# A change to a kernel

A Trainium2 kernel in Tile for eight cores. Each change is traced through the code before it is run; then its result is given, and at the end why.

## The inputs

From the reference program:

~~~python
kernel_name = 'mk_macaron_d1_jaxref_r8_d86179'
~~~

The reference program's inputs, by name, type and shape, before any split over the cores:

~~~text
L0_attn_x: bfloat16 [2, 1024, 128]
L0_attn_W_kv_down: bfloat16 [128, 128]
L0_attn_W_k_up: bfloat16 [128, 128]
L0_attn_W_v_up: bfloat16 [128, 128]
L0_attn_W_q: bfloat16 [128, 128]
L0_attn_W_q_rope: bfloat16 [128, 32]
L0_attn_W_k_rope: bfloat16 [128, 32]
L0_attn_W_o: bfloat16 [128, 128]
L0_ffn_gate_weight: bfloat16 [32, 128]
L0_ffn_gate_up_proj: bfloat16 [32, 192, 128]
L0_ffn_down_proj: bfloat16 [32, 128, 96]
~~~

## The kernel

This version passes the check below.

~~~python
import numpy as np
import ml_dtypes
import concourse.bass as bass
from concourse import mybir
BF = mybir.dt.bfloat16
F = mybir.dt.float32
I32 = mybir.dt.int32
H = mybir.dt.float16
ACT = mybir.ActivationFunctionType
OP = mybir.AluOpType
AX = mybir.AxisListType
GROUPS = [list(range(8))]
P = 128
SCALE = 1.0 / float(np.sqrt(40.0))
BIG = -30000.0
SAFE = 60.0
EPS = 1e-5
def input_shard_spec():
    c = ("core_a", "core_b", "hbm")
    return {"L0_ffn_gate_up_proj": (c, None, None), "L0_ffn_down_proj": (c, None, None)}
def _tables():
    inv = 1.0 / 10000.0 ** (np.arange(0, 32, 2, dtype=np.float32) / 32)
    fr = np.outer(np.arange(1024, dtype=np.float32), inv)
    cos, sin = np.cos(fr), np.sin(fr)
    pcf = np.zeros((8, P, 264), np.float16)
    pcb = np.zeros((8, P, P), np.float32)
    il = np.arange(16)
    for c in range(8):
        t = 8 * np.arange(P) + c
        pcf[c, :, 0:128] = 1.0
        for base in (32, 96):
            for half in (0, 16):
                pcf[c, base + half:base + half + 16, 0:128] = cos[t].T
                pcf[c, base + half:base + half + 16, 128:256] = sin[t].T
        pcf[c, :, 256:264] = (np.arange(8) < c).astype(np.float32)[None, :]
        for base in (0, 64):
            for cp in range(8):
                for r in range(16):
                    pcb[c, base + r, cp * 16 + r] = 1.0
                    if cp > c:
                        pcb[c, base + 16 + r, cp * 16 + r] = 1.0
    cb = np.zeros((P, 276), np.float32)
    cb[:, 0:128] = np.triu(np.ones((P, P)), 1)
    r = np.arange(P)
    for h in range(4):
        cb[:, 128 + h] = np.where((r // 32) % 2 == 1, 1.0, ((r % 32) // 8 == h).astype(np.float32))
    for base in (0, 64):
        for k in range(16):
            cb[base + k, 132:148] = BIG * (k > il)
            cb[base + 16 + k, 132:148] = BIG * (k == il)
    cb[:, 148:276] = np.repeat(cb[:, 128:132], 32, axis=1)
    bf = ml_dtypes.bfloat16
    return pcf, pcb.astype(bf), cb.astype(bf)
class S:
    pass
def ln(nc, wk, x, xn, epst, mhalf):
    st = wk.tile([P, 6], F, name="ln_st")
    mv = wk.tile([P, 2], F, name="ln_mv")
    rs = wk.tile([P, 1], F, name="ln_rs")
    nc.vector.bn_stats(out=st[:], in_=x)
    nc.vector.bn_aggr(out=mv[:], in_=st[:])
    nc.gpsimd.tensor_scalar(out=rs[:], in0=mv[:, 1:2], scalar1=EPS, scalar2=None, op0=OP.add)
    nc.gpsimd.tensor_tensor(out=rs[:], in0=rs[:], in1=mhalf, op=OP.pow)
    nc.vector.tensor_scalar(out=xn, in0=x, scalar1=mv[:, 0:1], scalar2=rs[:], op0=OP.subtract, op1=OP.mult)
def load(tc, s, ins, cp):
    nc = tc.nc
    pcf_h, pcb_h, cb_h = [nc.inline_tensor(a, name=n) for a, n in zip(_tables(), ("t_pcf", "t_pcb", "t_cb"))]
    s.xb = cp.tile([P, 2, P], BF, name="xb")
    s.cb = cp.tile([P, 276], BF, name="cb")
    s.pcf = cp.tile([P, 264], H, name="pcf")
    s.pcb = cp.tile([P, P], BF, name="pcb")
    s.gw = cp.tile([32, P], BF, name="gw")
    s.wg = cp.tile([P, 2, 3, P], BF, name="wg")
    s.dn = cp.tile([P, 4, 96], BF, name="dn")
    s.wd = cp.tile([P, P], BF, name="wd")
    s.up = cp.tile([P, 288], BF, name="up")
    s.wq = cp.tile([P, P], BF, name="wq")
    s.wqr = cp.tile([P, 32], BF, name="wqr")
    s.wop = cp.tile([P, 4, P], BF, name="wop")
    gu = ins["L0_ffn_gate_up_proj"]
    for g in range(2):
        nc.scalar.dma_start(out=s.wg[:, g, :, :], in_=gu[:, g * 96:(g + 1) * 96, :].rearrange("e (kj s) d -> e kj s d", s=3))
    pid = nc.sync.partition_id()
    nc.sync.dma_start(out=s.xb[:], in_=ins["L0_attn_x"].rearrange("b (i c) d -> i b c d", c=8)[:, :, bass.ds(pid, 1), :])
    s.warm = cp.tile([P, 1], F, name="warm")
    s.cf = cp.tile([P, P], F, name="cf")
    nc.vector.memset(s.warm[:], 0.0)
    s.one = cp.tile([P, P], BF, name="one")
    nc.vector.memset(s.one[:], 1.0)
    nc.scalar.activation(out=s.warm[:], in_=s.warm[:], func=ACT.Silu)
    nc.scalar.dma_start(out=s.gw[:], in_=ins["L0_ffn_gate_weight"][:, :])
    nc.scalar.dma_start(out=s.dn[:], in_=ins["L0_ffn_down_proj"].rearrange("e d f -> d e f"))
    nc.sync.dma_start(out=s.wd[:], in_=ins["L0_attn_W_kv_down"][:, :])
    nc.sync.dma_start(out=s.up[:, 0:128], in_=ins["L0_attn_W_k_up"][:, :])
    nc.sync.dma_start(out=s.up[:, 128:256], in_=ins["L0_attn_W_v_up"][:, :])
    nc.sync.dma_start(out=s.up[:, 256:288], in_=ins["L0_attn_W_k_rope"][:, :])
    nc.sync.dma_start(out=s.pcf[:], in_=pcf_h[bass.ds(pid, 1), :, :].rearrange("o p w -> (o p) w"))
    nc.sync.dma_start(out=s.wq[:], in_=ins["L0_attn_W_q"][:, :])
    nc.sync.dma_start(out=s.wqr[:], in_=ins["L0_attn_W_q_rope"][:, :])
    nc.sync.dma_start(out=s.cb[:], in_=cb_h[:, :])
    nc.sync.dma_start(out=s.pcb[:], in_=pcb_h[bass.ds(pid, 1), :, :].rearrange("o p w -> (o p) w"))
    s.mhalf = cp.tile([P, 1], F, name="mhalf")
    nc.gpsimd.memset(s.mhalf[:], -0.5)
    nc.gpsimd.memset(s.cf[:], 1.0)
    nc.gpsimd.affine_select(out=s.cf[:], in_=s.cf[:], pattern=[[-1, P]], base=0, channel_multiplier=1, compare_op=OP.is_equal, fill=0.0)
    s.idt = cp.tile([P, P], BF, name="idt")
    nc.vector.tensor_copy(out=s.idt[:], in_=s.cf[:])
    s.idb = s.idt[:]
    s.onesb = s.one[:]
    s.ub = s.cb[:, 0:128]
    s.mq = s.cb[:, 128:132]
    s.mrhs = s.cb[:, 132:148]
    s.mqx = s.cb[:, 148:276]
def load_late(tc, ins, s):
    wo = ins["L0_attn_W_o"].rearrange("(g h r) d -> h r g d", h=4, r=8)
    for h in range(4):
        tc.nc.sync.dma_start(out=s.wop[h * 32:h * 32 + 8, :, :], in_=wo[h])
def bcast(tc, dst, src, pat, view=None, stream=None):
    with tc.collective(replica_groups=GROUPS, shared_outs=[dst], sems=1, stream=stream) as cc:
        (recv,) = cc.sems
        n = cc.remote_dma_broadcast_einops(dst if view is None else view, src, remote_sem=recv, repeat=pat)
        cc.wait_inc(recv, n, acquire=[dst])
def route_local(nc, s, wk, ps, xnt32, mask, em, rec):
    pl = ps.tile([P, 32], F, tag="misc", name="pl")
    nc.tensor.matmul(pl[:], lhsT=xnt32, rhs=s.gt[:], start=True, stop=True)
    lg = wk.tile([P, 32], F, name="lg")
    m8 = wk.tile([P, 8], F, name="m8")
    rep = wk.tile([P, 32], F, name="rep")
    sm = wk.tile([P, 1], F, name="sm")
    nc.vector.tensor_copy(out=lg[:], in_=pl[:])
    nc.vector.max(out=m8[:], in_=lg[:])
    nc.vector.match_replace(out=rep[:], in_to_replace=m8[:], in_values=lg[:], imm_value=-3.0e38)
    nc.vector.tensor_tensor(out=mask, in0=rep[:], in1=lg[:], op=OP.not_equal)
    nm = wk.tile([P, 1], F, name="nm")
    th = wk.tile([P, 32], F, name="th")
    td = wk.tile([P, 32], F, name="td")
    nc.vector.tensor_scalar(out=nm[:], in0=m8[:, 0:1], scalar1=-0.5, scalar2=None, op0=OP.mult)
    nc.scalar.activation(out=th[:], in_=lg[:], func=ACT.Tanh, scale=0.5, bias=nm[:])
    nc.vector.tensor_scalar(out=td[:], in0=th[:], scalar1=-1.0, scalar2=1.0, op0=OP.mult, op1=OP.add)
    nc.vector.reciprocal(out=td[:], in_=td[:])
    nc.vector.scalar_tensor_tensor(out=td[:], in0=th[:], scalar=1.0, in1=td[:], op0=OP.add, op1=OP.mult)
    nc.vector.scalar_tensor_tensor(out=em, in0=td[:], scalar=1.0, in1=mask, op0=OP.mult, op1=OP.mult, accum_out=sm[:])
    nc.vector.reciprocal(out=rec, in_=sm[:])
    nc.vector.tensor_scalar(out=rec, in0=rec, scalar1=0.5, scalar2=None, op0=OP.mult)
def route_global(nc, s, wk, ps, mall, b, em, wexp):
    pp = ps.tile([P, 32], F, tag="misc", name="pp")
    seq = [(s.lm[:, r, :], mall(r, b)) for r in range(8)]
    if b:
        seq += [(s.onesb, mall(r, 0)) for r in range(8)]
    for k, (a, m) in enumerate(seq):
        nc.tensor.matmul(pp[:], lhsT=a, rhs=m, start=(k == 0), stop=(k == len(seq) - 1))
    wkx = wk.tile([P, 32, 4], H, name="wkx")
    nc.vector.scalar_tensor_tensor(out=wkx[:], in0=pp[:, :, None].to_broadcast([P, 32, 4]), scalar=127.5, in1=em[:, :, None].to_broadcast([P, 32, 4]), op0=OP.is_lt, op1=OP.mult)
    pe = ps.tile([P, P], F, tag="misc", name="pe")
    nc.tensor.matmul(pe[:], lhsT=wkx[:].rearrange("p e k -> p (e k)"), rhs=s.idb, start=True, stop=True)
    nc.scalar.copy(out=wexp, in_=pe[:])
def chunk_w(s, gu, j):
    return s.wt[:].rearrange("p r f -> p (r f)")[:, bass.ds(gu * 24 + j, P, step=48)]
def general(tc, s, outs):
    nc = tc.nc
    with tc.sbuf_pool(name="g_c", bufs=1) as gp, tc.sbuf_pool(name="g_w", bufs=2) as wk, tc.psum_pool(name="g_ps", bufs=2) as ps:
        xt = gp.tile([P, 2, P], F, name="g_x")
        nc.vector.tensor_copy(out=xt[:], in_=s.xb[:])
        def lnt(b, xnt, xnt32=None):
            xn = wk.tile([P, P], F, name="g_xn")
            ln(nc, wk, xt[:, b, :], xn[:], None, s.mhalf[:])
            pt = ps.tile([P, P], F, tag="misc", name="g_pt")
            nc.tensor.transpose(pt[:], xn[:], s.cf[:])
            nc.scalar.copy(out=xnt, in_=pt[:])
            if xnt32 is not None:
                nc.vector.tensor_copy(out=xnt32, in_=pt[:])
        def moe():
            mask = gp.tile([P, 2, 32], BF, name="g_mask")
            mall = gp.tile([P, 8, 2, 32], BF, name="g_mall")
            em = gp.tile([P, 2, 32], F, name="g_em")
            rec = gp.tile([P, 2], F, name="g_rec")
            xnt = gp.tile([P, 2, P], H, name="g_xnt")
            for b in range(2):
                x32 = wk.tile([P, P], F, name="g_x32")
                lnt(b, xnt[:, b, :], x32[:])
                route_local(nc, s, wk, ps, x32[:], mask[:, b, :], em[:, b, :], rec[:, b:b + 1])
            bcast(tc, mall[:], mask[:], "R p b e -> S p R b e")
            for b in range(2):
                wexp = wk.tile([P, P], H, name="g_wexp")
                route_global(nc, s, wk, ps, lambda r, bb: mall[:, r, bb, :], b, em[:, b, :], wexp[:])
                hw = wk.tile([P, 24, P], BF, name="g_hw")
                for j in range(24):
                    pgu = ps.tile([P, 2, P], F, tag="misc", name="g_pgu")
                    for gu in range(2):
                        nc.tensor.matmul(pgu[:, gu, :], lhsT=chunk_w(s, gu, j), rhs=xnt[:, b, :], start=True, stop=True)
                    sg = wk.tile([P, P], BF, name="g_sg")
                    h = wk.tile([P, P], BF, name="g_h")
                    nc.scalar.activation(out=sg[:], in_=pgu[:, 0, :], func=ACT.Silu)
                    nc.vector.tensor_mul(h[:], pgu[:, 1, :], sg[:])
                    nc.vector.tensor_mul(hw[:, j, :], h[:], wexp[:])
                po = ps.tile([P, P], F, tag="misc", name="g_po")
                for j in range(24):
                    nc.tensor.matmul(po[:], lhsT=hw[:, j, :], rhs=chunk_d(s, j), start=(j == 0), stop=(j == 23))
                nc.vector.scalar_tensor_tensor(out=xt[:, b, :], in0=po[:], scalar=rec[:, b:b + 1], in1=xt[:, b, :], op0=OP.mult, op1=OP.add)
        def attn():
            iv = gp.tile([P, 8, P], F, name="g_iv")
            cv = gp.tile([P, 1], F, name="g_cv")
            nc.gpsimd.iota(iv[:], pattern=[[1, 8], [8, P]], base=0, channel_multiplier=-8, allow_small_or_imprecise_dtypes=True)
            nc.vector.reduce_sum(out=cv[:], in_=s.pcf[:, 256:264], axis=AX.X)
            nc.vector.tensor_scalar(out=iv[:], in0=iv[:], scalar1=cv[:], scalar2=-3.0e37, op0=OP.is_gt, op1=OP.mult)
            kl = gp.tile([P, 2, 2, P], H, name="g_kl")
            ql = gp.tile([P, 2, 2, P], H, name="g_ql")
            vl = gp.tile([P, 2, P], H, name="g_vl")
            ka = gp.tile([P, 8, 2, 2, P], H, name="g_ka")
            va = gp.tile([P, 8, 2, P], H, name="g_va")
            for b in range(2):
                xnt = wk.tile([P, P], H, name="g_xa")
                lnt(b, xnt[:])
                for base, dst in ((0, kl), (3, ql)):
                    pk = ps.tile([P, 3, P], F, tag="misc", name="g_pk")
                    for a in range(3):
                        nc.tensor.matmul(pk[:, a, :], lhsT=s.wkq[:, base + a, :], rhs=xnt[:], start=(a == 0), stop=(a == 2), skip_group_check=True)
                    ms = wk.tile([P, P], F, name="g_ms")
                    nk = wk.tile([P, 2, P], F, name="g_nk")
                    nc.vector.tensor_mul(ms[:], pk[:, 2, :], s.pcf[:, 128:256])
                    nc.vector.tensor_mul(nk[:], pk[:, 0:2, :], s.pcf[:, None, 0:128].to_broadcast([P, 2, P]))
                    nc.vector.tensor_add(dst[:, b], nk[:], ms[:, None, :].to_broadcast([P, 2, P]))
                pv = ps.tile([P, P], F, tag="misc", name="g_pv")
                nc.tensor.matmul(pv[:], lhsT=xnt[:], rhs=s.wv[:], start=True, stop=True)
                nc.scalar.copy(out=vl[:, b, :], in_=pv[:])
            bcast(tc, ka[:].rearrange("p r b a t -> p r (b a t)"), kl[:].rearrange("p b a t -> p (b a t)"), "R p f -> S p R f")
            bcast(tc, va[:].rearrange("p r b t -> p r (b t)"), vl[:].rearrange("p b t -> p (b t)"), "R p f -> S p R f")
            for b in range(2):
                at = wk.tile([P, 16, 32], BF, name="g_at")
                nc.vector.memset(at[:], 0.0)
                for h in range(16):
                    g, h4 = h // 4, h % 4
                    a, r0 = g // 2, (g % 2) * 64
                    qh = wk.tile([P, P], H, name="g_qh")
                    nc.vector.tensor_mul(qh[r0:r0 + 64], ql[r0:r0 + 64, b, a, :], s.mq[r0:r0 + 64, h4:h4 + 1].to_broadcast([64, P]))
                    sc = wk.tile([P, 8, P], F, name="g_sc")
                    for c4 in range(2):
                        pq = ps.tile([P, 4, P], F, tag="misc", name="g_pq")
                        nc.tensor.matmul(pq[:], lhsT=qh[r0:r0 + 64], rhs=ka[r0:r0 + 64, c4 * 4:c4 * 4 + 4, b, a, :], start=True, stop=True)
                        nc.vector.tensor_add(sc[:, c4 * 4:c4 * 4 + 4, :], pq[:], iv[:, c4 * 4:c4 * 4 + 4, :])
                    mx = wk.tile([P, 1], F, name="g_mx")
                    nc.vector.tensor_reduce(out=mx[:], in_=sc[:], axis=AX.XY, op=OP.max)
                    nc.vector.tensor_scalar(out=mx[:], in0=mx[:], scalar1=-1.0, scalar2=None, op0=OP.mult)
                    w = wk.tile([P, 8, P], BF, name="g_w")
                    sm = wk.tile([P, 1], F, name="g_sm")
                    nc.scalar.activation(out=w[:], in_=sc[:], func=ACT.Exp, scale=1.0, bias=mx[:], accum_out=sm[:])
                    pw = ps.tile([P, 8, P], BF, tag="misc", name="g_pw")
                    for c in range(8):
                        nc.tensor.transpose(pw[:, c, :], w[:, c, :], s.idb)
                    wt = wk.tile([P, 8, P], BF, name="g_wt")
                    nc.vector.tensor_copy(out=wt[:], in_=pw[:])
                    po = ps.tile([P, 8], F, tag="misc", name="g_pav")
                    for c in range(8):
                        nc.tensor.matmul(po[:], lhsT=wt[:, c, :], rhs=va[:, c, b, h * 8:h * 8 + 8], start=(c == 0), stop=(c == 7))
                    nc.vector.reciprocal(out=sm[:], in_=sm[:])
                    nc.vector.tensor_scalar(out=at[:, h, 0:8], in0=po[:], scalar1=sm[:], scalar2=None, op0=OP.mult)
                pa = ps.tile([P, 4, P], BF, tag="misc", name="g_pa")
                for g in range(4):
                    nc.tensor.transpose(pa[:, g, :], at[:, 4 * g:4 * g + 4, :].rearrange("p a b -> p (a b)"), s.idb)
                att = wk.tile([P, 4, P], BF, name="g_att")
                nc.vector.tensor_copy(out=att[:], in_=pa[:])
                po2 = ps.tile([P, P], F, tag="misc", name="g_po2")
                for g in range(4):
                    nc.tensor.matmul(po2[:], lhsT=att[:, g, :], rhs=s.wop[:, g, :], start=(g == 0), stop=(g == 3))
                nc.vector.tensor_add(xt[:, b, :], xt[:, b, :], po2[:])
        moe()
        attn()
        moe()
        for b in range(2):
            fb = wk.tile([P, P], BF, name="g_fb")
            fa = gp.tile([P, 8, P], BF, name=f"g_fa{b}")
            nc.vector.tensor_copy(out=fb[:], in_=xt[:, b, :])
            bcast(tc, fa[:], fb[:], "R p d -> S p R d")
            nc.sync.dma_start(out=outs[0][b].rearrange("(i c) d -> i c d", c=8), in_=fa[:])
def route_local(nc, s, wk, ps, xnt32, mask, em, rec):
    softmax, fin = route_mask(nc, s, wk, ps, xnt32, mask)
    softmax()
    for _ in fin(em, rec):
        pass
def route_mask(nc, s, wk, ps, xnt32, mask):
    pl = ps.tile([P, 32], F, tag="misc", name="pl")
    nc.tensor.matmul(pl[:], lhsT=xnt32, rhs=s.gt[:], start=True, stop=True)
    m8 = wk.tile([P, 8], F, name="m8")
    lg = wk.tile([P, 32], F, name="lg")
    rep = wk.tile([P, 32], F, name="rep")
    nc.vector.max(out=m8[:], in_=pl[:])
    nc.vector.tensor_copy(out=lg[:], in_=pl[:])
    nc.vector.match_replace(out=rep[:], in_to_replace=m8[:], in_values=lg[:], imm_value=-3.0e38)
    nc.vector.tensor_tensor(out=mask, in0=rep[:], in1=lg[:], op=OP.not_equal)
    nm = wk.tile([P, 1], F, name="nm")
    th = wk.tile([P, 32], F, name="th")
    nc.vector.tensor_scalar(out=nm[:], in0=m8[:, 0:1], scalar1=-0.5, scalar2=None, op0=OP.mult)
    def softmax():
        nc.scalar.activation(out=th[:], in_=lg[:], func=ACT.Tanh, scale=0.5, bias=nm[:])
    def fin(em, rec):
        td = wk.tile([P, 32], F, name="td")
        sm = wk.tile([P, 1], F, name="sm")
        nc.vector.tensor_scalar(out=td[:], in0=th[:], scalar1=-1.0, scalar2=1.0, op0=OP.mult, op1=OP.add)
        yield
        nc.vector.reciprocal(out=td[:], in_=td[:])
        yield
        nc.vector.scalar_tensor_tensor(out=td[:], in0=th[:], scalar=1.0, in1=td[:], op0=OP.add, op1=OP.mult)
        yield
        nc.vector.scalar_tensor_tensor(out=em, in0=td[:], scalar=1.0, in1=mask, op0=OP.mult, op1=OP.mult, accum_out=sm[:])
        yield
        nc.vector.reciprocal(out=rec, in_=sm[:])
        yield
    return softmax, fin
def route_select(nc, s, wk, mall, b):
    ms = wk.tile([P, 8, 32], BF, name="msel")
    nc.vector.tensor_mul(ms[:], mall(slice(0, 8), b), s.ltx[:])
    return ms
def route_count(nc, s, wk, ps, mall, b, em, ms):
    pp = ps.tile([P, 32], F, tag="misc", name="pp")
    seq = [(s.ub, mall(r, b)) for r in range(8)]
    if b:
        seq += [(s.onesb, mall(r, 0)) for r in range(8)]
    seq += [(s.idb, ms[:, r, :]) for r in range(8)]
    for k, (a, m) in enumerate(seq):
        nc.tensor.matmul(pp[:], lhsT=a, rhs=m, start=(k == 0), stop=(k == len(seq) - 1))
    wkx = wk.tile([P, 32, 4], H, name="wkx")
    nc.vector.scalar_tensor_tensor(out=wkx[:], in0=pp[:, :, None].to_broadcast([P, 32, 4]), scalar=127.5, in1=em[:, :, None].to_broadcast([P, 32, 4]), op0=OP.is_lt, op1=OP.mult)
    return wkx
def route_expand(nc, s, ps, wkx, wexp, copy=None):
    pe = ps.tile([P, P], F, tag="misc", name="pe")
    nc.tensor.matmul(pe[:], lhsT=wkx[:].rearrange("p e k -> p (e k)"), rhs=s.idb, start=True, stop=True)
    (copy or nc.scalar.copy)(out=wexp, in_=pe[:])
def route_global(nc, s, wk, ps, mall, b, em, wexp):
    wkx = route_count(nc, s, wk, ps, mall, b, em, route_select(nc, s, wk, mall, b))
    route_expand(nc, s, ps, wkx, wexp)
def chunk_w(s, gu, j):
    return s.wt[j // 8][:].rearrange("p r f -> p (r f)")[:, bass.ds(gu * 8 + j % 8, P, step=16)]
def chunk_d(s, j):
    return s.dt[:, (j % 8) * 3 + j // 8, :]
def rope_k(nc, wk, cs, n, m, out, eng=None):
    ms = wk.tile([P, P], H, name="ms")
    nk = wk.tile([P, 2, P], H, name="nk")
    eng = eng or nc.vector
    eng.tensor_mul(ms[:], m, cs[:, 1, :])
    eng.tensor_mul(nk[:], n, cs[:, 0:1, :].to_broadcast([P, 2, P]))
    for a in range(2):
        eng.tensor_add(out(a), nk[:, a, :].rearrange("p (kb il) -> p kb il", il=16), ms[:].rearrange("p (kb il) -> p kb il", il=16))
def rope_q(nc, wk, cs, n, m, out, eng):
    mq = wk.tile([P, P], H, name="mq")
    nq = wk.tile([P, 2, P], H, name="nq")
    eng.tensor_mul(mq[:], m, cs[:, 1, :])
    eng.tensor_mul(nq[:], n, cs[:, 0:1, :].to_broadcast([P, 2, P]))
    yield
    eng.tensor_add(out, nq[:], mq[:, None, :].to_broadcast([P, 2, P]))
class Attention:
    def __init__(self, nc, tc, s, cp, wk, ps, cc, b, sems):
        self.nc, self.tc, self.s, self.wk, self.ps, self.cc, self.b = nc, tc, s, wk, ps, cc, b
        self.kl = cp.tile([P, 2, P], H, name=f"kl{b}")
        self.vl = cp.tile([P, P], H, name=f"vl{b}")
        self.ql = cp.tile([P, 2, P], H, name=f"ql{b}")
        self.qgat = cp.tile([P, 2, 4, P], H, name=f"qgat{b}")
        self.qblk = None if b else cp.tile([P, 2, 4, P], H, name=f"qblk{b}")
        self.kall = [cp.tile([P, 8, P], H, name=f"kall{b}{a}") for a in range(2)]
        self.vall = cp.tile([P, 8, P], H, name=f"vall{b}")
        self.vaug = cp.tile([P, 8, 16, 32], H, name=f"vaug{b}")
        self.st = cp.tile([P, 4], F, name=f"st{b}")
        self.ns = 1 if b else 3
        self.sall = cp.tile([P, 8, self.ns], F, name=f"sall{b}")
        self.smx = cp.tile([P, self.ns], F, name=f"smx{b}")
        self.sct = cp.tile([P, 1], F, name=f"sct{b}")
        self.sems = sems
        self.tiles = []
        for a in range(2):
            for kbs in ((0,), (1, 7), (2, 6), (3, 5)):
                self.tiles.append([(kb, a) for kb in kbs])
            if a == 0:
                self.tiles.append([(4, 0), (4, 1)])
        self.av = None
        self.live = {}
    def dsts(self):
        return [t[:] for t in (*self.kall, self.vall, self.sall)]
    def kview(self, a):
        return self.kl[:, a, :].rearrange("p (il kb) -> p kb il", kb=8)
    def send_k(self, a):
        gather(self.cc, self.sems[a], self.kall[a][:], self.kl[:, a, :], "R p f -> S p R f")
    def send_v(self):
        gather(self.cc, self.sems[2], self.vall[:], self.vl[:].rearrange_multi_partition("(kb il) d -> kb il d", il=16), "R kb il d -> S R il kb d",
               view=self.vall[:].rearrange_multi_partition("(r il) kb d -> r il kb d", il=16))
    def norms(self, k, eng):
        return self.norm_sums(self.squares(k, eng))
    def squares(self, k, eng):
        src = (self.kl, self.ql)[k]
        sq = self.wk.tile([P, 2, P], BF, name="sq")
        eng.tensor_mul(sq[:], src[:], src[:])
        return sq
    def norm_sums(self, sq):
        nc = self.nc
        pn = self.ps.tile([P, 2, P], F, tag="av" if self.b else "misc", name="pn", bufs=2)
        nc.tensor.matmul(pn[:], lhsT=self.s.onesb, rhs=sq[:], start=True, stop=True)
        return pn
    def largest(self, k, pn):
        k = self.ns if k else 0
        self.nc.vector.tensor_reduce(out=self.st[:, k:k + 1], in_=pn[:], axis=AX.XY, op=OP.max)
    def send_stats(self):
        gather(self.cc, self.sems[3], self.sall[:], self.st[:, 0:self.ns], "R p f -> S p R f")
    def gate_q(self):
        self.nc.vector.tensor_scalar(out=self.ql[:], in0=self.ql[:], scalar1=self.sct[:], scalar2=None, op0=OP.mult)
    def spread_q(self, gated, halves=(0, 1)):
        for a in halves:
            dst = (self.qgat if gated else self.qblk)[:, a].rearrange("p h (x t) -> p h x t", t=32)
            src = self.ql[:, a, :].rearrange("p (x t) -> p x t", t=32)[:, None].to_broadcast([P, 4, 4, 32])
            sel = self.s.mqx.rearrange("p (h t) -> p h t", t=32)[:, :, None, :].to_broadcast([P, 4, 4, 32])
            self.nc.vector.tensor_mul(dst, src, sel)
    def bound(self):
        nc = self.nc
        nc.vector.tensor_reduce(out=self.smx[:], in_=self.sall[:].rearrange("p r f -> p f r"), axis=AX.X, op=OP.max)
        nc.vector.tensor_scalar(out=self.sct[:], in0=self.smx[:, 0:1], scalar1=self.st[:, self.ns:self.ns + 1], scalar2=SAFE * SAFE, op0=OP.mult, op1=OP.is_le)
    def fill_v(self, first=None):
        for half in range(2):
            (self.nc.gpsimd if half or first is None else first).tensor_copy(out=self.vaug[:, 4 * half:4 * half + 4, :, 0:8], in_=self.vall[:, 4 * half:4 * half + 4, :].rearrange("p k (h r) -> p k h r", r=8))
    def scores(self, n, gated=True):
        qb = self.qgat if gated else self.qblk
        nc, s = self.nc, self.s
        sc = self.ps.tile([P, 2, 512], F, tag="sc", name="sc", bufs=2)
        wt = self.wk.tile([P, 2, 512], BF, name="wt", bufs=4)
        lay, off = [], 0
        for kb, a in self.tiles[n]:
            nq = P - 16 * kb
            lay.append((kb, a, off, nq))
            off += 4 * nq
        for k, (kb, a, off, nq) in enumerate(lay):
            for gp in range(2):
                r = slice(64 * gp, 64 * gp + 64)
                o = sc[:, gp, off:off + 4 * nq].rearrange("p (h q) -> p h q", h=4)
                nc.tensor.matmul(o, lhsT=self.kall[a][:].rearrange("p r f -> p (r f)")[r, bass.ds(kb, P, step=8)], rhs=qb[r, a, :, 16 * kb:P], start=(k == 0), stop=False, skip_group_check=True, tile_position=(64 * gp, 0))
        for k, (kb, a, off, nq) in enumerate(lay):
            for gp in range(2):
                r = slice(64 * gp, 64 * gp + 64)
                o = sc[:, gp, off:off + 4 * nq].rearrange("p (h q) -> p h q", h=4)
                nc.tensor.matmul(o[:, :, 0:16], lhsT=s.pcb[r, :], rhs=s.mrhs[r, None, :].to_broadcast([64, 4, 16]), start=False, stop=(k == len(lay) - 1), skip_group_check=True, tile_position=(64 * gp, 0))
        nc.scalar.activation(out=wt[:], in_=sc[:], func=ACT.Exp, scale=1.0 if gated else self.sct[:])
        self.live[n] = (wt, lay)
    def values(self, n):
        nc = self.nc
        wt, lay = self.live.pop(n)
        if self.av is None:
            self.av = self.ps.tile([P, 4, P], F, tag="av", name=f"av{self.b}", bufs=2)
        for k, (kb, a, off, nq) in enumerate(lay):
            for gp in range(2):
                g = 2 * a + gp
                for h in range(4):
                    nc.tensor.matmul(self.av[32 * h:32 * h + 32, g, 16 * kb:P], lhsT=self.vaug[:, kb, 4 * g + h, :], rhs=wt[:, gp, off + h * nq:off + (h + 1) * nq],
                                     start=(n == 0 and k == 0 and gp == 0), stop=(n == len(self.tiles) - 1 and k == len(lay) - 1 and gp == 1), skip_group_check=True, tile_position=(0, 32 * h))
    def turn(self, half):
        nc, s, wk = self.nc, self.s, self.wk
        if half == 0:
            self.t1 = wk.tile([P, 16, 32], F, name="t1")
            self.rc = wk.tile([P, 16], F, name="rc")
            self.at = wk.tile([P, 512], H, name="at")
        b, f = slice(8 * half, 8 * half + 8), slice(256 * half, 256 * half + 256)
        nc.vector.transpose(out=self.t1[:, b].rearrange("p a b -> p (a b)"), in_=self.av[:, 2 * half:2 * half + 2].rearrange("p a b -> p (a b)"))
        nc.vector.reciprocal(out=self.rc[:, b], in_=self.t1[:, b, 8])
        nc.vector.tensor_mul(s.apad[:, b, 0:8], self.t1[:, b, 0:8], self.rc[:, b, None].to_broadcast([P, 8, 8]))
        nc.vector.transpose(out=self.at[:, f], in_=s.apad[:, b].rearrange("p a b -> p (a b)"))
    def project(self, half):
        nc, s = self.nc, self.s
        if half == 0:
            self.pwo = self.ps.tile([P, P], F, tag="misc", name="pwo")
        for g in (2 * half, 2 * half + 1):
            nc.tensor.matmul(self.pwo[:], lhsT=self.at[:, g * P:(g + 1) * P], rhs=s.wop[:, g, :], start=(g == 0), stop=(g == 3))
    def join(self, xin, xout):
        self.nc.vector.tensor_add(xout, self.pwo[:], xin)
class Moe:
    def __init__(self, nc, s, cp, wk, ps, tag):
        self.nc, self.s, self.wk, self.ps = nc, s, wk, ps
        self.h = cp.tile([P, 24, P], H, name="h" + tag)
        self.hw = cp.tile([P, 24, P], H, name="hw" + tag)
        self.wexp = cp.tile([P, P], H, name="wexp" + tag)
        self.em = cp.tile([P, 32], F, name="em" + tag)
        self.rec = cp.tile([P, 1], F, name="rec" + tag)
        self.pend = {}
        self.done = 0
    def hidden(self, q, xnt, act=False, spare=False):
        self.products(q, xnt, spare)
        self.gate(q, act)
    def products(self, q, xnt, spare=False):
        nc = self.nc
        if spare:
            pg = [self.ps.tile([P, 4, P], F, tag="av", name=f"av_gu{k}", bufs=2)[:] for k in range(2)]
        else:
            pg = self.ps.tile([P, 2, 4, P], F, tag="sc", name="sc_gu", bufs=2)
            pg = [pg[:, k] for k in range(2)]
        for gu in range(2):
            for j in range(4):
                nc.tensor.matmul(pg[gu][:, j, :], lhsT=chunk_w(self.s, gu, 4 * q + j), rhs=xnt, start=(j == 0), stop=(j == 3), skip_group_check=True)
        self.pend[q] = pg
    def gate(self, q, act):
        nc, pg = self.nc, self.pend[q]
        if act:
            sg = self.wk.tile([P, 4, P], H, name="sgh")
            uu = self.wk.tile([P, 4, P], H, name="uuh")
            nc.scalar.activation(out=sg[:], in_=pg[0], func=ACT.Silu)
            nc.scalar.copy(out=uu[:], in_=pg[1])
            self.pend[q] = (uu[:], sg[:])
        else:
            sg = self.wk.tile([P, 4, P], F, name="sg")
            nc.scalar.activation(out=sg[:], in_=pg[0], func=ACT.Silu)
            self.pend[q] = (pg[1], sg[:])
    def mul(self, q, pool=False):
        u, sg = self.pend.pop(q)
        (self.nc.gpsimd if pool else self.nc.vector).tensor_mul(self.h[:, 4 * q:4 * q + 4, :], u, sg)
    def weigh(self, q, pool=False):
        (self.nc.gpsimd if pool else self.nc.vector).tensor_mul(self.hw[:, 4 * q:4 * q + 4, :], self.h[:, 4 * q:4 * q + 4, :], self.wexp[:, None, :].to_broadcast([P, 4, P]))
    def down(self, q):
        if self.done == 0:
            self.po = self.ps.tile([P, P], F, tag="misc", name="po")
        for j in range(4 * q, 4 * q + 4):
            self.nc.tensor.matmul(self.po[:], lhsT=self.hw[:, j, :], rhs=chunk_d(self.s, j), start=(self.done == 0), stop=(self.done == 23))
            self.done += 1
    def add(self, xin, xout):
        self.nc.vector.scalar_tensor_tensor(out=xout, in0=self.po[:], scalar=self.rec[:], in1=xin, op0=OP.mult, op1=OP.add)
def gather(cc, sem, dst, src, pat, view=None):
    n = cc.remote_dma_broadcast_einops(dst if view is None else view, src, remote_sem=sem, repeat=pat)
    cc.wait_inc(sem, n, acquire=[dst])
def fast(tc, s, ins, outs, cp, wk, ps):
    nc = tc.nc
    s.apad = cp.tile([P, 16, 32], H, name="apad")
    x1 = cp.tile([P, P], F, name="x1")
    x2 = cp.tile([P, P], F, name="x2")
    fb = [cp.tile([P, P], BF, name=f"fb{b}") for b in range(2)]
    fa = [cp.tile([P, 8, P], BF, name=f"fa{b}") for b in range(2)]
    s.wt = [cp.tile([P, 8, 256], BF, name=f"wt{k}") for k in range(3)]
    wtl = cp.tile([P, 3, 16, 2, 8], BF, name="wtl")
    s.dt = cp.tile([P, 24, P], BF, name="dt")
    dtp = cp.tile([P, 3, P], BF, name="dtp")
    s.gt = cp.tile([P, 32], F, name="gt")
    s.ltx = cp.tile([P, 8, 32], BF, name="ltx")
    s.wkq = cp.tile([P, 6, P], H, name="wkq")
    s.wv = cp.tile([P, P], H, name="wv")
    mask = [cp.tile([P, 32 + k], BF, name=f"mask{k}") for k in range(2)]
    mall = [cp.tile([P, 8, 32 + k], BF, name=f"mall{k}") for k in range(2)]
    m1, m3 = (Moe(nc, s, cp, wk, ps, k) for k in "13")
    at = {}
    ones = float(np.array([0x3C003C00], np.uint32).view(np.float32)[0])
    def stats(x, tag):
        st = wk.tile([P, 6], F, name="ln_st")
        mv = cp.tile([P, 2], F, name="mv_" + tag)
        nc.vector.bn_stats(out=st[:], in_=x)
        nc.vector.bn_aggr(out=mv[:], in_=st[:])
        return mv
    def rstd(mv, tag):
        rs = cp.tile([P, 1], F, name="rs_" + tag)
        ve = cp.tile([P, 1], F, name="ve_" + tag)
        nc.vector.tensor_scalar(out=ve[:], in0=mv[:, 1:2], scalar1=EPS, scalar2=None, op0=OP.add)
        nc.gpsimd.tensor_tensor(out=rs[:], in0=ve[:], in1=s.mhalf[:], op=OP.pow)
        return rs
    def norm(x, mv, rs):
        xn = wk.tile([P, P], F, name="xn")
        nc.vector.tensor_scalar(out=xn[:], in0=x, scalar1=mv[:, 0:1], scalar2=rs[:], op0=OP.subtract, op1=OP.mult)
        return xn
    def flip(xn):
        pt = ps.tile([P, P], F, tag="misc", name="ptx")
        nc.tensor.transpose(pt[:], xn[:], s.cf[:])
        return pt
    def f16(pt, tag, copy):
        xnt = cp.tile([P, P], H, name="xnt_" + tag)
        copy(out=xnt[:], in_=pt[:])
        return xnt
    def f32(pt, tag):
        x32 = cp.tile([P, P], F, name="x32_" + tag)
        nc.vector.tensor_copy(out=x32[:], in_=pt[:])
        return x32
    def emit(b, sem):
        gather(cc, sem, fa[b][:], fb[b][:], "R p d -> S p R d")
        nc.sync.dma_start(out=outs[0][b].rearrange("(i c) d -> i c d", c=8), in_=fa[b][:])
    a1 = Attention(nc, tc, s, cp, wk, ps, None, 1, None)
    a0 = Attention(nc, tc, s, cp, wk, ps, None, 0, None)
    shared = [t[:] for t in (*s.wt, s.dt, *mall, *fa)] + a1.dsts() + a0.dsts()
    with tc.collective(replica_groups=GROUPS, shared_outs=shared, sems=16) as cc, tc.manual_schedule():
        S = list(cc.sems)
        a1.cc = a0.cc = cc
        a1.sems, a0.sems = S[8:12], S[12:16]
        load(tc, s, ins, cp)
        nc.vector.memset(s.apad[:].rearrange("p a b -> p (a b)").bitcast(F), 0.0)
        nc.vector.memset(s.wkq[:, 2, :], 0.0)
        nc.vector.memset(s.wkq[:, 5, :], 0.0)
        nc.gpsimd.memset(a1.vaug[:].rearrange("p a b c -> p (a b c)").bitcast(F), ones)
        def wflip(k, copy):
            pw = ps.tile([P, 2, 16, 8], BF, tag="misc", name="pw")
            for g in range(2):
                nc.tensor.transpose(pw[:, g, :, :].rearrange("p a b -> p (a b)"), s.wg[:, g, k, :], s.idb)
            copy(out=wtl[:, k].rearrange("p e g j -> p g e j"), in_=pw[:])
            gather(cc, S[k], s.wt[k][:], wtl[:, k].rearrange("p e g j -> p (e g j)"), "R p f -> S p R f")
        def keep_warm(n, tag="av"):
            dw = ps.tile([P, 4, P], F, tag=tag, name="dw", bufs=2)
            for k in range(n):
                nc.tensor.matmul(dw[:, 0, :], lhsT=s.onesb, rhs=s.onesb, start=True, stop=True)
        keep_warm(24)
        wflip(0, nc.vector.tensor_copy)
        mva = stats(s.xb[:, 0, :], "a")
        rsa = rstd(mva, "a")
        mvc = stats(s.xb[:, 1, :], "c")
        rsc = rstd(mvc, "c")
        keep_warm(2)
        wflip(1, nc.scalar.copy)
        keep_warm(2)
        wflip(2, nc.scalar.copy)
        wdt = cp.tile([P, P], BF, name="wdt")
        pw = ps.tile([P, P], BF, tag="misc", name="pwd")
        nc.tensor.transpose(pw[:], s.wd[:], s.idb)
        nc.vector.tensor_copy(out=wdt[:], in_=pw[:])
        pg = ps.tile([P, 32], BF, tag="misc", name="pg")
        nc.tensor.transpose(pg[:], s.gw[:], s.idb[0:32, 0:32])
        nc.scalar.copy(out=s.gt[:], in_=pg[:])
        kv = s.wkq[:].rearrange("p a (c r) -> p a c r", r=64)
        def largest_weight(g):
            nc.vector.tensor_reduce(out=a0.st[:, 1 + g:2 + g], in_=wtl[:, :, :, g, :].rearrange("p s e j -> p (s e) j"), axis=AX.XY, op=OP.max, apply_absolute_value=True)
        keep_warm(4)
        pf = ps.tile([P, 288], F, tag="av", name="pf", bufs=2)
        nc.tensor.matmul(pf[:], lhsT=wdt[:], rhs=s.up[:], start=True, stop=True)
        nc.scalar.copy(out=kv[:, 0:2, :, 0:32], in_=pf[:, 0:128].rearrange("p (a c r) -> p a c r", a=2, c=2))
        nc.scalar.copy(out=kv[:, 0:2, :, 32:64], in_=pf[:, None, None, 256:288].to_broadcast([P, 2, 2, 32]))
        nc.scalar.mul(out=kv[:, 2, :, 32:48], in_=pf[:, None, 272:288].to_broadcast([P, 2, 16]), mul=-1.0)
        nc.scalar.copy(out=kv[:, 2, :, 48:64], in_=pf[:, None, 256:272].to_broadcast([P, 2, 16]))
        xa = norm(s.xb[:, 0, :], mva, rsa)
        largest_weight(0)
        pt = flip(xa)
        xnta = f16(pt, "a", nc.scalar.copy)
        x32a = f32(flip(xa), "a")
        nc.scalar.copy(out=s.wv[:], in_=pf[:, 128:256])
        xc = norm(s.xb[:, 1, :], mvc, rsc)
        largest_weight(1)
        keep_warm(4)
        pc = flip(xc)
        xntc = f16(pc, "c", nc.scalar.copy)
        cs = s.pcf[:, 0:256].rearrange("p (k t) -> p k t", k=2)
        smax1, fin1 = route_mask(nc, s, wk, ps, x32a[:], mask[0][:])
        nc.gpsimd.tensor_scalar(out=kv[:, 3:5, :, 0:32], in0=s.wq[:].rearrange("p (a c r) -> p a c r", a=2, c=2), scalar1=SCALE, scalar2=None, op0=OP.mult)
        for a in range(2):
            nc.gpsimd.tensor_scalar(out=kv[:, 3 + a, :, 32:64], in0=s.wqr[:, None, :].to_broadcast([P, 2, 32]), scalar1=SCALE, scalar2=None, op0=OP.mult)
        nc.gpsimd.tensor_scalar(out=kv[:, 5, :, 32:48], in0=s.wqr[:, None, 16:32].to_broadcast([P, 2, 16]), scalar1=-SCALE, scalar2=None, op0=OP.mult)
        nc.gpsimd.tensor_scalar(out=kv[:, 5, :, 48:64], in0=s.wqr[:, None, 0:16].to_broadcast([P, 2, 16]), scalar1=SCALE, scalar2=None, op0=OP.mult)
        gather(cc, S[4], mall[0][:], mask[0][:], "R p e -> S p R e")
        def keys(xnt):
            pk = ps.tile([P, 3, P], F, tag="misc", name="pk")
            for a in range(3):
                nc.tensor.matmul(pk[:, a, :], lhsT=s.wkq[:, a, :], rhs=xnt, start=(a == 0), stop=(a == 2), skip_group_check=True)
            pv = ps.tile([P, P], F, tag="av", name="pv", bufs=2)
            nc.tensor.matmul(pv[:], lhsT=xnt, rhs=s.wv[:], start=True, stop=True)
            return pk, pv
        def queries(xnt):
            pq = ps.tile([P, 3, P], F, tag="misc", name="pq")
            for a in range(3):
                nc.tensor.matmul(pq[:, a, :], lhsT=s.wkq[:, 3 + a, :], rhs=xnt, start=(a == 0), stop=(a == 2), skip_group_check=True)
            return pq
        mall1 = lambda r, _: mall[0][:, r, :]
        m1.hidden(0, xnta[:], act=True)
        pk, pv = keys(xntc[:])
        smax1()
        rope_k(nc, wk, cs, pk[:, 0:2, :], pk[:, 2, :], a1.kview)
        sqk = a1.squares(0, nc.gpsimd)
        nc.gpsimd.tensor_copy(out=s.ltx[:], in_=s.pcf[:, 256:264, None].to_broadcast([P, 8, 32]))
        m1.products(1, xnta[:])
        dnv = s.dn[:].rearrange("p e f -> p (e f)")
        pd = ps.tile([P, 3, P], BF, tag="misc", name="pd")
        for k in range(3):
            nc.tensor.transpose(pd[:, k, :], dnv[:, bass.ds(k, P, step=3)], s.idb)
        nc.scalar.mul(out=dtp[:], in_=pd[:], mul=0.5)
        gather(cc, S[3], s.dt[:], dtp[:].rearrange_multi_partition("(q j) k d -> q j (k d)", j=8), "R q j f -> S R q j f",
               view=s.dt[:].rearrange_multi_partition("(r q) (j k) d -> r q j (k d)", q=16, j=8))
        a1.send_k(0)
        a1.send_k(1)
        m1.gate(1, True)
        f1 = fin1(m1.em[:], m1.rec[:])
        next(f1)
        m1.mul(0)
        for _ in f1:
            pass
        m1.products(2, xnta[:])
        pq = queries(xntc[:])
        pq16 = cp.tile([P, 3, P], H, name="pq16")
        nc.scalar.copy(out=pq16[:], in_=pq[:])
        m1.gate(2, False)
        for _ in rope_q(nc, wk, cs, pq16[:, 0:2, :], pq16[:, 2, :], a1.ql[:], nc.gpsimd):
            pass
        sqq = a1.squares(1, nc.gpsimd)
        pnk = a1.norm_sums(sqk)
        m1.mul(1)
        a1.largest(0, pnk)
        a1.send_stats()
        sel = route_select(nc, s, wk, mall1, 0)
        m1.products(3, xnta[:])
        m1.gate(3, True)
        nc.scalar.copy(out=a1.vl[:], in_=pv[:])
        a1.send_v()
        m1.mul(2)
        wkx = route_count(nc, s, wk, ps, mall1, 0, m1.em[:], sel)
        m1.hidden(4, xnta[:], act=True)
        m1.mul(3)
        route_expand(nc, s, ps, wkx, m1.wexp[:], nc.vector.tensor_copy)
        m1.weigh(1, pool=True)
        m1.weigh(2, pool=True)
        m1.weigh(0)
        m1.products(5, xnta[:])
        m1.gate(5, False)
        pnq = a1.norm_sums(sqq)
        keep_warm(4)
        nc.scalar.activation(out=s.warm[:], in_=s.warm[:], func=ACT.Exp)
        a1.largest(1, pnq)
        a1.bound()
        a1.gate_q()
        a1.spread_q(True)
        m1.weigh(3, pool=True)
        a1.fill_v()
        m1.mul(4)
        m1.down(0)
        m1.down(1)
        a1.scores(0)
        m1.mul(5)
        a1.scores(1)
        m1.weigh(4)
        m1.weigh(5)
        m1.down(2)
        m1.down(3)
        a1.scores(2)
        m1.down(4)
        m1.down(5)
        nc.gpsimd.memset(s.wop[:].rearrange("p a b -> p (a b)").bitcast(F), 0.0)
        load_late(tc, ins, s)
        m1.add(s.xb[:, 0, :], x1[:])
        mvd = stats(x1[:], "d")
        rsd = rstd(mvd, "d")
        nc.gpsimd.memset(a0.vaug[:].rearrange("p a b c -> p (a b c)").bitcast(F), ones)
        a1.scores(3)
        a1.values(0)
        a1.scores(4)
        a1.values(1)
        xd = norm(x1[:], mvd, rsd)
        a1.scores(5)
        pt = flip(xd)
        xntd = f16(pt, "d", nc.vector.tensor_copy)
        a1.values(2)
        pk, pv = keys(xntd[:])
        a1.scores(6)
        pq = queries(xntd[:])
        a1.values(3)
        rope_k(nc, wk, cs, pk[:, 0:2, :], pk[:, 2, :], a0.kview)
        a0.send_k(0)
        sqk = a0.squares(0, nc.vector)
        pn = a0.norm_sums(sqk)
        a1.scores(7)
        q0 = rope_q(nc, wk, cs, pq[:, 0:2, :], pq[:, 2, :], a0.ql[:], nc.vector)
        next(q0)
        a1.values(4)
        a0.largest(0, pn)
        a0.send_stats()
        next(q0, None)
        sqq = a0.squares(1, nc.vector)
        pn = a0.norm_sums(sqq)
        a1.scores(8)
        a1.values(5)
        a0.spread_q(False, (0,))
        a0.largest(1, pn)
        nc.vector.tensor_copy(out=a0.vl[:], in_=pv[:])
        a0.send_v()
        a0.send_k(1)
        a0.bound()
        a0.gate_q()
        a0.spread_q(True)
        a0.fill_v(nc.vector)
        a1.values(6)
        a0.scores(0, gated=False)
        a1.values(7)
        a0.scores(1, gated=False)
        a1.values(8)
        mn = cp.tile([P, 4], F, name="mn")
        fine0 = cp.tile([P, 1], F, name="fine0")
        fine = cp.tile([P, 1], I32, name="fine")
        wsq = cp.tile([P, 2], F, name="wsq")
        ones32 = cp.tile([P, P], F, name="ones32")
        def full(k):
            pc = ps.tile([P, 32], F, tag="misc", name="pc")
            for r in range(8):
                nc.tensor.matmul(pc[:], lhsT=s.onesb, rhs=mall[k][:, r, 0:32], start=(r == 0), stop=(r == 7))
            return pc
        def filled(k):
            nc.vector.tensor_reduce(out=mn[:, k:k + 1], in_=full(k)[:], axis=AX.X, op=OP.min)
        nc.gpsimd.memset(ones32[:], 1.0)
        a1.turn(0)
        a1.turn(1)
        for n in range(9):
            if n < 7:
                a0.scores(n + 2)
            a0.values(n)
            if n < 7:
                keep_warm(1, "misc")
            if n == 2:
                a1.project(0)
                a1.project(1)
                a1.join(s.xb[:, 1, :], fb[1][:])
                emit(1, S[7])
            if n == 3:
                filled(0)
                nc.vector.tensor_mul(wsq[:], a0.smx[:, 1:3], a0.smx[:, 1:3])
            if n == 4:
                pw2 = ps.tile([P, 2], F, tag="misc", name="pw2")
                nc.tensor.matmul(pw2[:], lhsT=ones32[:], rhs=wsq[:], start=True, stop=True)
                nc.vector.tensor_copy(out=wsq[:], in_=pw2[:])
                a0.turn(0)
            if n == 6:
                nc.vector.tensor_scalar(out=mn[:, 3:4], in0=wsq[:, 0:1], scalar1=wsq[:, 1:2], scalar2=(60000.0 / 128.0) ** 2, op0=OP.mult, op1=OP.is_le)
                nc.vector.scalar_tensor_tensor(out=fine0[:], in0=mn[:, 0:1], scalar=127.5, in1=mn[:, 3:4], op0=OP.is_ge, op1=OP.mult)
                nc.vector.tensor_mul(mask[1][:, 32:33], a0.sct[:], a1.sct[:])
        nc.scalar.activation(out=s.warm[:], in_=s.warm[:], func=ACT.Silu)
        a0.turn(1)
        a0.project(0)
        keep_warm(12, "misc")
        a0.project(1)
        a0.join(x1[:], x2[:])
        keep_warm(18, "misc")
        mve = stats(x2[:], "e")
        rse = rstd(mve, "e")
        xe = norm(x2[:], mve, rse)
        pt = flip(xe)
        xnte = f16(pt, "e", nc.scalar.copy)
        x32e = f32(flip(xe), "e")
        mall3 = lambda r, _: mall[1][:, r, 0:32]
        m3.hidden(0, xnte[:], act=True)
        smax3, fin3 = route_mask(nc, s, wk, ps, x32e[:], mask[1][:, 0:32])
        gather(cc, S[5], mall[1][:], mask[1][:], "R p e -> S p R e")
        smax3()
        m3.hidden(1, xnte[:])
        m3.mul(0)
        f3 = fin3(m3.em[:], m3.rec[:])
        m3.hidden(2, xnte[:], act=True, spare=True)
        m3.products(3, xnte[:])
        next(f3)
        next(f3)
        next(f3)
        sel = route_select(nc, s, wk, mall3, 0)
        next(f3)
        m3.mul(1)
        wkx = route_count(nc, s, wk, ps, mall3, 0, m3.em[:], sel)
        m3.gate(3, True)
        m3.mul(2, pool=True)
        route_expand(nc, s, ps, wkx, m3.wexp[:], nc.vector.tensor_copy)
        m3.hidden(4, xnte[:], act=True)
        pc = full(1)
        next(f3)
        m3.weigh(0)
        m3.weigh(1)
        m3.weigh(2, pool=True)
        m3.mul(3)
        m3.hidden(5, xnte[:])
        m3.down(0)
        m3.down(1)
        nc.vector.tensor_reduce(out=mn[:, 2:3], in_=mall[1][:, :, 32:33], axis=AX.XY, op=OP.min)
        nc.vector.tensor_reduce(out=mn[:, 1:2], in_=pc[:], axis=AX.X, op=OP.min)
        m3.weigh(3)
        m3.mul(4)
        m3.down(2)
        m3.down(3)
        m3.mul(5)
        m3.weigh(4)
        m3.down(4)
        m3.weigh(5)
        m3.down(5)
        nc.vector.tensor_mul(mn[:, 2:3], mn[:, 2:3], fine0[:])
        nc.vector.tensor_scalar(out=fine[:], in0=mn[:, 1:2], scalar1=127.5, scalar2=mn[:, 2:3], op0=OP.is_ge, op1=OP.mult)
        m3.add(x2[:], fb[0][:])
        emit(0, S[6])
    return fine
def kernel(tc, ins, outs):
    nc = tc.nc
    with tc.sbuf_pool(name="cp", bufs=1) as cp:
        with tc.sbuf_pool(name="wk", bufs=2) as wk, tc.psum_pool(name="ps", bufs=2) as ps:
            s = S()
            fine = fast(tc, s, ins, outs, cp, wk, ps)
        flag = nc.values_load(fine[0:1, 0:1], min_val=0, max_val=1)
        with tc.If(flag < 1):
            general(tc, s, outs)
~~~

## The check

Each version is built for the chip and then run in the instruction-level simulator with its race detector on. The run must end, and the outputs must be finite and agree with the reference within bounds. A version can fail by a data race, a semaphore race, a deadlock, NaN or inf, wrong values, a read of memory that it has not written, or a refusal by the build. The simulator fills memory that was never written with NaN and refuses most reads of bytes that still belong to an earlier tile. Tile gives a tile its slot at its first write; tiles of one tag take their slots in the order in which the code first writes them, while other ready work may be reordered; a deadlock over slots is found when the kernel is built.

## Change 1, to the kernel above

~~~diff
--- before.py
+++ after.py
@@ -89,7 +89,6 @@
     nc.vector.memset(s.one[:], 1.0)
     nc.scalar.activation(out=s.warm[:], in_=s.warm[:], func=ACT.Silu)
     nc.scalar.dma_start(out=s.gw[:], in_=ins["L0_ffn_gate_weight"][:, :])
-    nc.scalar.dma_start(out=s.dn[:], in_=ins["L0_ffn_down_proj"].rearrange("e d f -> d e f"))
     nc.sync.dma_start(out=s.wd[:], in_=ins["L0_attn_W_kv_down"][:, :])
     nc.sync.dma_start(out=s.up[:, 0:128], in_=ins["L0_attn_W_k_up"][:, :])
     nc.sync.dma_start(out=s.up[:, 128:256], in_=ins["L0_attn_W_v_up"][:, :])
@@ -97,6 +96,7 @@
     nc.sync.dma_start(out=s.pcf[:], in_=pcf_h[bass.ds(pid, 1), :, :].rearrange("o p w -> (o p) w"))
     nc.sync.dma_start(out=s.wq[:], in_=ins["L0_attn_W_q"][:, :])
     nc.sync.dma_start(out=s.wqr[:], in_=ins["L0_attn_W_q_rope"][:, :])
+    nc.sync.dma_start(out=s.dn[:], in_=ins["L0_ffn_down_proj"].rearrange("e d f -> d e f"))
     nc.sync.dma_start(out=s.cb[:], in_=cb_h[:, :])
     nc.sync.dma_start(out=s.pcb[:], in_=pcb_h[bass.ds(pid, 1), :, :].rearrange("o p w -> (o p) w"))
     s.mhalf = cp.tile([P, 1], F, name="mhalf")
@@ -598,8 +598,6 @@
         rsc = rstd(mvc, "c")
         keep_warm(2)
         wflip(1, nc.scalar.copy)
-        keep_warm(2)
-        wflip(2, nc.scalar.copy)
         wdt = cp.tile([P, P], BF, name="wdt")
         pw = ps.tile([P, P], BF, tag="misc", name="pwd")
         nc.tensor.transpose(pw[:], s.wd[:], s.idb)
@@ -618,13 +616,13 @@
         nc.scalar.mul(out=kv[:, 2, :, 32:48], in_=pf[:, None, 272:288].to_broadcast([P, 2, 16]), mul=-1.0)
         nc.scalar.copy(out=kv[:, 2, :, 48:64], in_=pf[:, None, 256:272].to_broadcast([P, 2, 16]))
         xa = norm(s.xb[:, 0, :], mva, rsa)
-        largest_weight(0)
         pt = flip(xa)
         xnta = f16(pt, "a", nc.scalar.copy)
         x32a = f32(flip(xa), "a")
+        wflip(2, nc.scalar.copy)
         nc.scalar.copy(out=s.wv[:], in_=pf[:, 128:256])
         xc = norm(s.xb[:, 1, :], mvc, rsc)
-        largest_weight(1)
+        largest_weight(0)
         keep_warm(4)
         pc = flip(xc)
         xntc = f16(pc, "c", nc.scalar.copy)
@@ -656,13 +654,6 @@
         sqk = a1.squares(0, nc.gpsimd)
         nc.gpsimd.tensor_copy(out=s.ltx[:], in_=s.pcf[:, 256:264, None].to_broadcast([P, 8, 32]))
         m1.products(1, xnta[:])
-        dnv = s.dn[:].rearrange("p e f -> p (e f)")
-        pd = ps.tile([P, 3, P], BF, tag="misc", name="pd")
-        for k in range(3):
-            nc.tensor.transpose(pd[:, k, :], dnv[:, bass.ds(k, P, step=3)], s.idb)
-        nc.scalar.mul(out=dtp[:], in_=pd[:], mul=0.5)
-        gather(cc, S[3], s.dt[:], dtp[:].rearrange_multi_partition("(q j) k d -> q j (k d)", j=8), "R q j f -> S R q j f",
-               view=s.dt[:].rearrange_multi_partition("(r q) (j k) d -> r q j (k d)", q=16, j=8))
         a1.send_k(0)
         a1.send_k(1)
         m1.gate(1, True)
@@ -674,11 +665,18 @@
         m1.products(2, xnta[:])
         pq = queries(xntc[:])
         pq16 = cp.tile([P, 3, P], H, name="pq16")
+        m1.gate(2, False)
         nc.scalar.copy(out=pq16[:], in_=pq[:])
-        m1.gate(2, False)
         for _ in rope_q(nc, wk, cs, pq16[:, 0:2, :], pq16[:, 2, :], a1.ql[:], nc.gpsimd):
             pass
         sqq = a1.squares(1, nc.gpsimd)
+        dnv = s.dn[:].rearrange("p e f -> p (e f)")
+        pd = ps.tile([P, 3, P], BF, tag="misc", name="pd")
+        for k in range(3):
+            nc.tensor.transpose(pd[:, k, :], dnv[:, bass.ds(k, P, step=3)], s.idb)
+        nc.scalar.mul(out=dtp[:], in_=pd[:], mul=0.5)
+        gather(cc, S[3], s.dt[:], dtp[:].rearrange_multi_partition("(q j) k d -> q j (k d)", j=8), "R q j f -> S R q j f",
+               view=s.dt[:].rearrange_multi_partition("(r q) (j k) d -> r q j (k d)", q=16, j=8))
         pnk = a1.norm_sums(sqk)
         m1.mul(1)
         a1.largest(0, pnk)
@@ -725,6 +723,7 @@
         m1.add(s.xb[:, 0, :], x1[:])
         mvd = stats(x1[:], "d")
         rsd = rstd(mvd, "d")
+        largest_weight(1)
         nc.gpsimd.memset(a0.vaug[:].rearrange("p a b c -> p (a b c)").bitcast(F), ones)
         a1.scores(3)
         a1.values(0)
@@ -836,17 +835,19 @@
         next(f3)
         m3.mul(1)
         wkx = route_count(nc, s, wk, ps, mall3, 0, m3.em[:], sel)
+        m3.products(4, xnte[:])
         m3.gate(3, True)
         m3.mul(2, pool=True)
         route_expand(nc, s, ps, wkx, m3.wexp[:], nc.vector.tensor_copy)
-        m3.hidden(4, xnte[:], act=True)
+        m3.products(5, xnte[:])
+        m3.gate(4, True)
         pc = full(1)
         next(f3)
         m3.weigh(0)
         m3.weigh(1)
         m3.weigh(2, pool=True)
         m3.mul(3)
-        m3.hidden(5, xnte[:])
+        m3.gate(5, False)
         m3.down(0)
         m3.down(1)
         nc.vector.tensor_reduce(out=mn[:, 2:3], in_=mall[1][:, :, 32:33], axis=AX.XY, op=OP.min)
~~~

### Trace

1. Hunks in order.
 - Loads: the `s.dn` DMA moves from `nc.scalar` to `nc.sync`, before `s.cb`.
 - `wflip(2, nc.scalar.copy)` moves after `x32a`; one `keep_warm(2)` ("av" tile) goes.
 - `largest_weight(0)` moves after `xc`.
 - The `pd`/`dtp`/`S[3]` block moves from before `send_k` to after `squares(1)` (tag "misc").
 - `m1.gate(2, False)` swaps with the `pq16` copy.
 - `largest_weight(1)` moves after `rsd`; it writes `a0.st[:, 2:3]`.
 - m3: `products(4)` rises above `gate(3)`, `products(5)` above `gate(4)`, and `gate(5)` stays after `mul(3)` (tag "sc").

2. `s.dn` is read only by the `pd` transposes, through `dnv`. Its single load is still written earlier in the code, so Tile sees the write before the read. The Trainium skill's DMA page says that SP and ACT both issue HWDGE and share the same 16 engines; this plain copy is legal from either. Completion must come from a semaphore, which Tile derives from the `s.dn` access, not from queue position. Closed.

3. Does anything read `wtl[:, 2]` or `s.wt[2]` before the moved `wflip(2)`? `largest_weight(g)` reads `wtl[:, :, :, g, :]`, all three k. `largest_weight(0)` is now written after `wflip(2)`, and `largest_weight(1)` much later. `chunk_w` uses `s.wt[j // 8]`; index 2 begins at j=16, that is q=4, and the first is `m1.hidden(4, ...)`. So the reads follow the writer and its `S[2]` wait.

4. `largest_weight` targets: g=0 fills `a0.st[:,1]`, g=1 fills `a0.st[:,2]`. `a0.send_stats()` sends columns 0 to 2, as `ns` is 3. It comes after `a0.largest(0, pn)`, well after `rsd`. `largest(1)` writes column 3. No unwritten column is sent, and `wtl` has not been rewritten in between.

5. "misc" (2 slots, one bank each) early on: pw0, pw1, pwd, pg, ptx, ptx, pw2, ptx, pl, pk, pq, pd, pp. Each of pw0 to pl is drained by a copy or DVE read written before its second successor needs a slot. For pw2 it is enough that the first ptx is drained, by `f16` on ACT, written earlier. For pq it is enough that pl is drained, by the `max` and `lg` copy. For pd it is enough that pk is, by the two `rope_k` multiplies, on DVE ahead of `mul(0)`. For pp it is enough that pq is, by the `pq16` copy, written before `route_count`. No slot waits on later work.

6. "av": `pf` lives until the `s.wv` copy, now behind `wflip(2)`'s ACT copy. That copy needs only the pw2 transposes on TensorE, which precede `keep_warm(4)` and do not need an "av" slot. The later `dw` takes the slot other than `pf`, or waits on `pf`'s already issued copy. `pv` then holds one until the `a1.vl` copy and `pnk` takes the other, as the order there is unchanged. Closed.

7. Could the swapped ACT order jam? ACT now runs gate(1), gate(2), pq16, `dtp` mul, gate(3). gate(2) needs `products(2)`, whose "sc" slot was freed by gate(0). TensorE runs products(2), queries, pd, pnk, with pq's slot free by step 5. gate(2)'s `sg` tile has no earlier holder blocking it. No cycle appears.

8. `S[3]`: the send of `dtp` comes after `send_k`, with its own semaphore, and all cores run one program, so every core's send stands ahead of its own reads of the data. `s.dt` is first read in `m1.down(0)`, written after `spread_q`; `acquire=[dst]` covers it. `dtp` has one writer.

9. m3 "sc" by hand: products(0) slot 0, freed by gate(0, act). products(1) slot 1, freed by `mul(1)`. products(2) is spare, on "av". products(3) slot 0. For products(4) it is enough that slot 1 is freed: is `mul(1)` ahead of it? The line `m3.mul(1)` stands before `route_count`, and its inputs come from products(1) and gate(1). For products(5) it is enough that products(3)'s slot is freed too, by `gate(3, True)`, which is written above it and copies both halves. gate(4) frees products(4)'s slot.

10. `sgh`/`uuh` (2 slots): gates 0, 2, 3, 4. gate(3) reuses gate(0)'s after `mul(0)`; gate(4) reuses gate(2)'s after `m3.mul(2, pool=True)`, still written before it. `pend` keys: products(4) and (5) store before `gate(4)`, `gate(5)`, and `mul(4)`, `mul(5)` follow those gates. "misc" order pp, pe, pc, po is unchanged. Banks: 4 for sc, 2 av, 2 misc.

11. No fault was found. The riskiest step is `products(4)` taking an "sc" slot, for which it is enough that `m3.mul(1)` is written earlier. The change is forecast to pass.

Verdict before the run: it passes the check (chance of passing: 92 in 100).

### Result

The version passed the check.

## Why change 1 passed

A near version read memory that it had not written, or went out of bounds:

~~~text
concourse.bass_interp.WorkerFailure: Worker process crashed during simulation: 1 (exit code 1), 3 (exit code 1), 4 (exit code 1), 6 (exit code 1), 7 (exit code 1), 8 (exit code 1)
Worker 1 raised RuntimeError: Attempt to read data for sbuf tensor wtl_113 (id: 16) accessed memory that's partially uninitialized
(The other workers' errors are in this exception's `raised`, and on stderr.)
~~~

From that version to this one:

~~~diff
--- before.py
+++ after.py
@@ -617,5 +617,4 @@
         nc.scalar.copy(out=kv[:, 2, :, 48:64], in_=pf[:, None, 256:272].to_broadcast([P, 2, 16]))
         xa = norm(s.xb[:, 0, :], mva, rsa)
-        largest_weight(0)
         pt = flip(xa)
         xnta = f16(pt, "a", nc.scalar.copy)
@@ -624,5 +623,5 @@
         nc.scalar.copy(out=s.wv[:], in_=pf[:, 128:256])
         xc = norm(s.xb[:, 1, :], mvc, rsc)
-        largest_weight(1)
+        largest_weight(0)
         keep_warm(4)
         pc = flip(xc)
@@ -725,4 +724,5 @@
         mvd = stats(x1[:], "d")
         rsd = rstd(mvd, "d")
+        largest_weight(1)
         nc.gpsimd.memset(a0.vaug[:].rearrange("p a b c -> p (a b c)").bitcast(F), ones)
         a1.scores(3)
~~~

The change could most easily have broken at `wtl`. Moving `wflip(2, nc.scalar.copy)` below `x32a` makes the third slice `wtl[:, 2]` get its only write, `copy(out=wtl[:, k]...)`, later in the code. `largest_weight(g)` reads `wtl[:, :, :, g, :]`, which spans all three k.

The near version moved the flip but left `largest_weight(0)` just after `xa = norm(...)`, ahead of it. Tile orders a read behind writes already traced, so nothing made that read wait for the third slice. The simulator stopped with "sbuf tensor wtl_113 ... partially uninitialized", which fits slices 0 and 1 written and slice 2 not; the message does not name the reading instruction, but the only other reads of `wtl` are the sends in `wflip`, each of one slice after its own copy, and `largest_weight(1)` stood after the flip, so the read is that of `largest_weight(0)`.

In this version `largest_weight(0)` follows `xc = norm(...)`, after `wflip(2)`, and `largest_weight(1)` follows `rsd`. Both still precede `a0.send_stats()`, which sends `a0.st` columns 0 to 2. The near version's `largest_weight(1)` already stood after the flip, so its further move is not what cured the failure. The rule comes from the code and the message: a read must be written after the writes that fill its bytes.

On a chip. No chip run of this version is shown, and a pass in the simulator leaves that open.

The trace in hindsight. The forecast was right. Step 3 decided it: it asked whether anything reads `wtl[:, 2]` before the moved flip and saw that `largest_weight(g)` reads "all three k". Step 4 closed the other end at `a0.send_stats()`.

Recounted: q=4 is the first group with j // 8 = 2; `sgh` goes to m3 gates 0, 2, 3, 4; banks are 4 + 2 + 2 = 8.

The pass, by way of the build, settles the slot doubts of steps 5, 6, 9 and 10 and the queue doubt of step 7.

To carry over. When a producer that fills one slice of a tile is moved later, look for every reader of the whole tile, including side computations such as a maximum, and check that each is still written after the last slice.
